# Two cross-attention layers with feed-forward blocks, the second with quantized weights

A Trainium2 kernel in Tile, and a series of changes to it. Each change is traced through the code, then its result is given.

The kernel keeps 1024 tokens in `xs` and runs two layers over them. Most float32 matmuls are done as three float32r products of high and low parts (`mm3`). Layer 0 runs as two interleaved generators, `A` and `B`. Layer 1 attention is a software pipeline of 64 units: `round_(n)` walks the list `ROUND`, in which a string runs the tasks registered under that kind and a pair runs a step on unit n plus an offset. Weights, keys, values and transposed tiles pass through DRAM and small rotating pools, while `int_dma` and `int_sub` turn integer feed-forward weights into float tiles `wint`. The framework's dependency tracking places the semaphores and gives out slots, and inside `tc.manual_schedule()` the order of the code sets the order of the work.

## The inputs

The reference program's inputs, by name, type and shape:

~~~text
x: float32 [8, 128, 512]
ctx_4096: float32 [8, 128, 512]
mask_1x1xSxS2_ff0: float32 [1, 1, 128, 128]
L0_xattn_Wq: float32 [512, 512]
L0_xattn_bq: float32 [512]
L0_xattn_Wk: float32 [512, 512]
L0_xattn_bk: float32 [512]
L0_ffn_W: float32 [512, 512]
L0_ffn_b: float32 [512]
L0_ffn_A: float32 [64, 512]
L0_ffn_B: float32 [512, 64]
L0_ffn_gate_w: float32 [4, 512]
L0_ffn_gate_b: float32 [4]
L1_xattn_q_proj_w: float32 [4096, 512]
L1_xattn_k_proj_w: float32 [1024, 512]
L1_xattn_v_proj_w: float32 [1024, 512]
L1_xattn_o_proj_w: float32 [512, 4096]
L1_xattn_q_norm_w: float32 [128]
L1_xattn_k_norm_w: float32 [128]
L1_ffn_gate_w: int32 [512, 1792]
L1_ffn_gate_z: int32 [4, 1792]
L1_ffn_gate_s: float32 [4, 1792]
L1_ffn_up_w: int32 [512, 1792]
L1_ffn_up_z: int32 [4, 1792]
L1_ffn_up_s: float32 [4, 1792]
L1_ffn_down_w: int32 [1792, 512]
L1_ffn_down_z: int32 [14, 512]
L1_ffn_down_s: float32 [14, 512]
~~~

## The kernel

This version passes the check below.

~~~python
import math
from contextlib import ExitStack, nullcontext
import concourse.bass as bass
import concourse.tile as tile
from concourse import mybir
from concourse.masks import make_identity
from concourse._compat import with_exitstack
F32 = mybir.dt.float32
F32R = mybir.dt.float32r
I32 = mybir.dt.int32
AF = mybir.ActivationFunctionType
ALU = mybir.AluOpType
AX = mybir.AxisListType
PSUM = bass.MemoryType.PSUM
P = 128
D = 512
KT = D // P
NB = 8
HB = 4
TOK = HB * P
NG = 8
NREP = 4
HD = 128
SQ = 32
NQ = P // SQ
IC = 1792
NI = IC // P
LN_EPS = 1e-5
RMS_EPS = 1e-5
def f32(ap):
    return ap.bitcast(F32)
@with_exitstack
def tile_layers(ctx: ExitStack, tc: tile.TileContext, t, out: bass.AP):
    nc = tc.nc
    def pool(stack, name, bufs, space=None, side="left"):
        kw = {"side": side}
        if space is not None:
            kw["space"] = space
        return stack.enter_context(tc.tile_pool(name=name, bufs=bufs, reuse_waits="tile", **kw))
    const = pool(ctx, "const", 1)
    stage = pool(ctx, "stage", 3)
    small = pool(ctx, "small", 3)
    big = pool(ctx, "big", 2)
    dram = ctx.enter_context(tc.tile_pool(name="dram", bufs=1, space=bass.MemoryType.DRAM))
    ident = const.tile([P, P], F32, name="ident")
    make_identity(nc, ident)
    nhalf = const.tile([P, 16], F32, name="nhalf")
    nc.vector.memset(nhalf, -0.5)
    def split_pool(h, lo, src):
        nc.gpsimd.tensor_scalar(h, src, 1.0, 1.0, ALU.mult, ALU.mult)
        nc.gpsimd.tensor_tensor(lo, src, f32(h), ALU.subtract)
    def split_fast(h, lo, src):
        nc.scalar.copy(h, src)
        nc.vector.tensor_tensor(lo, src, f32(h), ALU.subtract)
    def load_split(dram_ap, h, lo, split, n=D):
        s = stage.tile([P, D], F32, name="wstage")
        nc.sync.dma_start(s[:, :n], dram_ap)
        split(h, lo, s[:, :n])
    def mm3(o, ah, al, bh, bl, start, stop):
        nc.tensor.matmul(o, ah, bl, start=start, stop=False)
        nc.tensor.matmul(o, ah, bh, start=False, stop=False)
        nc.tensor.matmul(o, al, bh, start=False, stop=stop)
    def layernorm_stats(x):
        st = small.tile([P, 6], F32, name="bnst")
        nc.vector.bn_stats(st, x)
        mv = small.tile([P, 2], F32, name="mv")
        nc.vector.bn_aggr(mv, st)
        rstd = small.tile([P, 1], F32, name="rstd")
        nc.gpsimd.tensor_scalar(rstd, mv[:, 1:2], 1.0, LN_EPS, ALU.mult, ALU.add)
        nc.gpsimd.tensor_tensor(rstd, rstd, nhalf[:, 0:1], ALU.pow)
        return mv, rstd
    def layernorm_x(x, stats=None):
        mv, rstd = stats or layernorm_stats(x)
        xn = stage.tile([P, D], F32, name="xn", bufs=2)
        nc.vector.tensor_scalar(xn, x, mv[:, 0:1], rstd, ALU.subtract, ALU.mult)
        return xn
    def layernorm_t(xn, nh, nl, cols, ps_tr, extra=None, tag="tr"):
        tp = ps_tr.tile([P, KT, P], F32, name=tag)
        for k in range(KT):
            nc.tensor.transpose(tp[:, k, :], xn[:, k * P : (k + 1) * P], ident)
        nc.scalar.copy(nh[:, :, cols], tp)
        nc.vector.tensor_tensor(nl[:, :, cols], tp, f32(nh[:, :, cols]), ALU.subtract)
        if extra is not None:
            nc.scalar.copy(extra[:, :, cols], tp)
    def layernorm_T(hf, ps_tr, extra=None):
        nh = big.tile([P, KT, TOK], F32R, name="xnT_h")
        nl = big.tile([P, KT, TOK], F32R, name="xnT_l")
        for b in range(HB):
            layernorm_t(layernorm_x(xs[hf][:, b, :]), nh, nl, slice(b * P, (b + 1) * P), ps_tr, extra)
        return nh, nl
    xs = [const.tile([P, HB, D], F32, name=f"xs{hf}") for hf in range(2)]
    NE = 5
    LAG = 3
    skv = ctx.enter_context(ExitStack())
    cpool = pool(skv, "cpool", 1, side="right")
    kvp = pool(skv, "kvp", 2, side="right")
    s0 = ctx.enter_context(ExitStack())
    w0 = pool(s0, "w0", 1)
    l0 = pool(s0, "l0", 1)
    cTh = [cpool.tile([P, KT, TOK], F32R, name=f"cT_h{hf}") for hf in range(2)]
    cTl = [cpool.tile([P, KT, TOK], F32R, name=f"cT_l{hf}") for hf in range(2)]
    def load_ctxT(hf, split):
        for k in range(KT):
            load_split(
                t["ctxT"][k * P : (k + 1) * P, hf * TOK : (hf + 1) * TOK],
                cTh[hf][:, k, :], cTl[hf][:, k, :], split,
            )
    ps_kv = pool(skv, "ps_kv", 3, PSUM, "right")
    sln = skv.enter_context(ExitStack())
    ps_tr = pool(sln, "ps_tr", 2, PSUM, "right")
    ps_s = pool(s0, "ps_s", 1, PSUM)
    ps_mm = pool(s0, "ps_mm", 2, PSUM)
    wts = {}
    def tile_w0(nm):
        wts[nm] = tuple(
            w0.tile([P, KT, D], F32R, name=("wq0_" if nm == "WqT" else "wkf0_") + p) for p in "hl"
        )
    tile_w0("WqT")
    tile_w0("WkT")
    def load_w0(nm, split):
        h, lo = wts[nm]
        for k in range(KT):
            load_split(t[nm][k * P : (k + 1) * P, :], h[:, k, :], lo[:, k, :], split)
    bq_sb = w0.tile([P, KT], F32, name="bq_sb")
    bk_sb = w0.tile([P, KT], F32, name="bk_sb")
    b0 = w0.tile([P, D], F32, name="b0")
    gb = w0.tile([P, 4], F32, name="gb")
    ag = w0.tile([P, KT, P], F32, name="ag")
    bTh, bTl = (w0.tile([P, D], F32R, name=f"bT_{p}") for p in "hl")
    nc.vector.memset(ag[:, :, 68:128], 0.0)
    scale0 = 1.0 / math.sqrt(D)
    def proj_T(w, src, bias, dst):
        for j in range(KT):
            ps = ps_mm.tile([P, TOK], F32, name="mm")
            cols = slice(j * P, (j + 1) * P)
            for k in range(KT):
                mm3(
                    ps, w[0][:, k, cols], w[1][:, k, cols], src[0][:, k, :], src[1][:, k, :],
                    k == 0, k == KT - 1,
                )
            nc.scalar.activation(dst[:, j, :], ps, AF.Identity, bias=bias[:, j : j + 1])
    def layer0(hf):
        xt = xs[hf]
        xn = layernorm_T(hf, ps_tr)
        kT = l0.tile([P, KT, TOK], F32, name="k0T", bufs=2)
        proj_T(wts["WkT"], (cTh[hf], cTl[hf]), bk_sb, kT)
        yield
        qT = l0.tile([P, KT, TOK], F32, name="qx", bufs=2)
        proj_T(wts["WqT"], xn, bq_sb, qT)
        yield
        sp = ps_s.tile([P, HB, P], F32, name="s")
        for b in range(HB):
            cols = slice(b * P, (b + 1) * P)
            for j in range(KT):
                nc.tensor.matmul(
                    sp[:, b, :], qT[:, j, cols], kT[:, j, cols], start=(j == 0), stop=(j == KT - 1)
                )
        nm = small.tile([P, HB], F32, name="nm")
        nc.vector.tensor_reduce(nm, sp, AX.X, ALU.max, negate=True)
        nms = l0.tile([P, HB], F32, name="nms")
        nc.vector.tensor_scalar(nms, nm, scale0, None, ALU.mult)
        pr = l0.tile([P, HB, P], F32, name="p0")
        sm = small.tile([P, HB], F32, name="sm")
        for b in range(HB):
            nc.scalar.activation(
                pr[:, b, :], sp[:, b, :], AF.Exp, bias=nms[:, b : b + 1], scale=scale0,
                accum_out=sm[:, b : b + 1],
            )
        rs = small.tile([P, HB], F32, name="rs")
        nc.vector.reciprocal(rs, sm)
        yield
        tp = ps_tr.tile([P, HB, P], F32, name="tr")
        for b in range(HB):
            nc.tensor.transpose(tp[:, b, :], pr[:, b, :], ident)
        pTh = l0.tile([P, HB, P], F32R, name="p0T")
        pTl = l0.tile([P, HB, P], F32, name="p0").bitcast(F32R)
        nc.scalar.copy(pTh, tp)
        nc.vector.tensor_tensor(pTl, tp, f32(pTh), ALU.subtract)
        for b in range(HB):
            ch, cl = (l0.tile([P, D], F32R, name=f"cn_{p}", bufs=1) for p in "hl")
            load_split(t["ctx"][hf * HB + b], ch, cl, split_pool)
            ps = ps_mm.tile([P, D], F32, name="mm")
            mm3(ps, pTh[:, b, :], pTl[:, b, :], ch, cl, True, True)
            nc.vector.scalar_tensor_tensor(
                xt[:, b, :], ps, rs[:, b : b + 1], xt[:, b, :], ALU.mult, ALU.add
            )
        yield
        xf = l0.tile([P, KT, TOK], F32, name="qx", bufs=2)
        nh, nl = layernorm_T(hf, ps_tr, xf)
        for b in range(HB):
            nc.gpsimd.tensor_tensor(xt[:, b, :], xt[:, b, :], b0, ALU.add)
        yield
        agp = ps_s.tile([P, HB, P], F32, name="s")
        for b in range(HB):
            cols = slice(b * P, (b + 1) * P)
            for k in range(KT):
                nc.tensor.matmul(
                    agp[:, b, :], xf[:, k, cols], ag[:, k, :], start=(k == 0), stop=(k == KT - 1)
                )
        gs = l0.tile([P, HB, 4], F32, name="gs")
        nc.vector.tensor_tensor(
            gs, agp[:, :, 64:68], gb.unsqueeze(1).to_broadcast([P, HB, 4]), ALU.add
        )
        gm = l0.tile([P, HB], F32, name="gm")
        nc.vector.tensor_reduce(gm, gs, AX.X, ALU.max)
        ge = l0.tile([P, HB, 4], F32, name="ge")
        nc.vector.tensor_tensor(ge, gs, gm.unsqueeze(2).to_broadcast([P, HB, 4]), ALU.subtract)
        nc.scalar.activation(ge, ge, AF.Exp)
        gsum = l0.tile([P, HB], F32, name="gsum")
        nc.vector.tensor_reduce(gsum, ge, AX.X, ALU.add)
        nc.vector.reciprocal(gsum, gsum)
        nc.vector.tensor_tensor(ge, ge, gsum.unsqueeze(2).to_broadcast([P, HB, 4]), ALU.mult)
        top = l0.tile([P, HB], F32, name="top")
        nc.vector.tensor_reduce(top, ge, AX.X, ALU.max)
        rtop = l0.tile([P, HB], F32, name="rtop")
        nc.vector.reciprocal(rtop, top)
        fac = l0.tile([P, HB, 4], F32, name="fac")
        nc.vector.tensor_tensor(fac[:, :, 0], top, rtop, ALU.mult)
        hi = l0.tile([P, HB, 4], F32, name="ghi")
        lo_ = l0.tile([P, HB, 4], F32, name="glo")
        nc.vector.tensor_copy(hi[:, :, 3], gs[:, :, 3])
        nc.vector.tensor_tensor(hi[:, :, 2], gs[:, :, 2], gs[:, :, 3], ALU.max)
        nc.vector.tensor_tensor(hi[:, :, 1], gs[:, :, 1], hi[:, :, 2], ALU.max)
        nc.vector.tensor_copy(lo_[:, :, 1], gs[:, :, 0])
        nc.vector.tensor_tensor(lo_[:, :, 2], gs[:, :, 1], lo_[:, :, 1], ALU.max)
        nc.vector.tensor_tensor(lo_[:, :, 3], gs[:, :, 2], lo_[:, :, 2], ALU.max)
        nc.vector.tensor_tensor(fac[:, :, 1:4], hi[:, :, 1:4], lo_[:, :, 1:4], ALU.is_gt)
        nc.vector.tensor_tensor(
            fac[:, :, 1:4], fac[:, :, 1:4], fac[:, :, 0:1].to_broadcast([P, HB, 3]), ALU.mult
        )
        hm = l0.tile([P, HB, P], F32, name="p0")
        for j, (a, z) in enumerate(((0, 8), (8, 16), (16, 32), (32, 64))):
            nc.vector.tensor_tensor(
                hm[:, :, 64 + a : 64 + z], agp[:, :, a:z], fac[:, :, j : j + 1].to_broadcast([P, HB, z - a]),
                ALU.mult,
            )
        nc.scalar.copy(hm[:, :, 0:64].bitcast(F32R), hm[:, :, 64:128])
        nc.vector.tensor_tensor(
            hm[:, :, 64:128].bitcast(F32R), hm[:, :, 64:128], hm[:, :, 0:64], ALU.subtract
        )
        yield
        tp = ps_tr.tile([P, HB, P], F32, name="tr")
        for b in range(HB):
            nc.tensor.transpose(tp[:, b, :], hm[:, b, :], ident)
        hmT = l0.tile([P, HB, P], F32R, name="p0T")
        nc.scalar.copy(hmT, tp)
        wh, wl = wts["WT"]
        for b in range(HB):
            cols = slice(b * P, (b + 1) * P)
            ps = ps_mm.tile([P, D], F32, name="mm")
            for k in range(KT):
                mm3(ps, nh[:, k, cols], nl[:, k, cols], wh[:, k, :], wl[:, k, :], k == 0, False)
            nc.tensor.matmul(ps, hmT[:, b, :], bTl, start=False, stop=False)
            nc.tensor.matmul(ps, hmT[:, b, :], bTh, start=False, stop=True)
            nc.vector.tensor_tensor(xt[:, b, :], ps, xt[:, b, :], ALU.add)
    wk_st, cT_st = (l0.tile([P, KT, TOK], F32, name="qx", bufs=2) for _ in range(2))
    wq_st = l0.tile([P, KT, TOK], F32, name="k0T", bufs=2)
    for k in range(KT):
        rows = slice(k * P, (k + 1) * P)
        nc.sync.dma_start(cT_st[:, k, :], t["ctxT"][rows, 0:TOK])
        nc.sync.dma_start(wk_st[:, k, :], t["WkT"][rows, :])
    for b in range(HB):
        nc.sync.dma_start(xs[0][:, b, :], t["x"][b])
    nc.sync.dma_start(bk_sb, t["bk"])
    nc.sync.dma_start(bq_sb, t["bq"])
    for k in range(KT):
        nc.sync.dma_start(wq_st[:, k, :], t["WqT"][k * P : (k + 1) * P, :])
    h, lo = wts["WkT"]
    for k in range(KT):
        split_fast(cTh[0][:, k, :], cTl[0][:, k, :], cT_st[:, k, :])
        split_fast(h[:, k, :], lo[:, k, :], wk_st[:, k, :])
    h, lo = wts["WqT"]
    for k in range(KT):
        (split_pool if k > 1 else split_fast)(h[:, k, :], lo[:, k, :], wq_st[:, k, :])
    A, B = layer0(0), layer0(1)
    next(A)
    load_ctxT(1, split_pool)
    for b in range(HB):
        nc.sync.dma_start(xs[1][:, b, :], t["x"][HB + b])
    nc.sync.dma_start(b0, t["ffn_b"].to_broadcast([P, D]))
    nc.sync.dma_start(gb, t["gate_b"].to_broadcast([P, 4]))
    nc.sync.dma_start(ag[:, :, 0:64], t["AT"].rearrange("(k p) r -> p k r", p=P))
    nc.sync.dma_start(ag[:, :, 64:68], t["gwT"].rearrange("(k p) r -> p k r", p=P))
    bs = stage.tile([P, D], F32, name="wstage")
    nc.sync.dma_start(bs[0:64, :], t["BT"])
    nc.sync.dma_start(bs[64:128, :], t["BT"])
    split_pool(bTh, bTl, bs)
    next(B)
    next(A)
    tile_w0("WT")
    load_w0("WT", split_pool)
    next(B)
    done = False
    order = [A, B]
    while order:
        for it in list(order):
            try:
                next(it)
            except StopIteration:
                order.remove(it)
    def rms_factor(ssq, n, kind):
        ms = small.tile([P, 4], F32, name="ms" + kind)
        nc.gpsimd.tensor_scalar(ms[:, :n], ssq, 1.0 / HD, RMS_EPS, ALU.mult, ALU.add)
        r = small.tile([P, 4], F32, name="rr" + kind)
        nc.gpsimd.tensor_tensor(r[:, :n], ms[:, :n], nhalf[:, :n], ALU.pow)
        return r
    wqn = const.tile([P, HD], F32, name="wqn")
    wkn = const.tile([P, HD], F32, name="wkn")
    nc.sync.dma_start(wqn, t["qnw"].to_broadcast([P, HD]))
    nc.sync.dma_start(wkn, t["knw"].to_broadcast([P, HD]))
    nc.vector.scalar_tensor_tensor(wkn, wkn, 1.0 / math.sqrt(HD), wqn, ALU.mult, ALU.mult)
    kT_d, v_d = {}, {}
    for g in range(NG):
        for hf in range(2):
            kT_d[g, hf] = dram.tile([P, NQ, HB * SQ], F32, name=f"kT_d{g}_{hf}")
            v_d[g, hf] = dram.tile([2, P, HB * HD], F32, name=f"v_d{g}_{hf}")
    kvw, kvo = {}, {}
    def kv_load(g):
        wst = kvw[g] = kvp.tile([P, KT, 2 * HD], F32, name="wkv", bufs=1)
        nc.sync.dma_start(wst, t["kvT"][g].rearrange("(k p) n -> p k n", p=P))
    def kv_cut(g):
        wst = kvw[g]
        wh, wl = kvw[g] = tuple(kvp.tile([P, KT, 2 * HD], F32R, name=f"wkv_{p}") for p in "hl")
        for k in range(KT):
            split_fast(wh[:, k, :], wl[:, k, :], wst[:, k, :])
    def kv_part(g, hf, b0_):
        wh, wl = kvw[g]
        if b0_ == 0:
            kvo[g, hf] = (
                kvp.tile([P, HB, HD], F32, name="kn", bufs=1),
                kvp.tile([P, HB, HD], F32R, name="vh"),
                kvp.tile([P, HB, HD], F32R, name="vl"),
            )
        kn, vh, vl = kvo[g, hf]
        ps = ps_kv.tile([P, 2, 2 * HD], F32, name="kv")
        for i in range(2):
            cols = slice((b0_ + i) * P, (b0_ + i + 1) * P)
            for k in range(KT):
                mm3(
                    ps[:, i, :], cTh[hf][:, k, cols], cTl[hf][:, k, cols], wh[:, k, :], wl[:, k, :],
                    k == 0, k == KT - 1,
                )
        ssq = small.tile([P, 2], F32, name="kssq")
        for i in range(2):
            junk = small.tile([P, HD], F32, name="junk", bufs=2)
            nc.scalar.activation(junk, ps[:, i, 0:HD], AF.Square, accum_out=ssq[:, i : i + 1])
        bs = slice(b0_, b0_ + 2)
        nc.scalar.copy(vh[:, bs, :], ps[:, :, HD:])
        nc.vector.tensor_tensor(vl[:, bs, :], ps[:, :, HD:], f32(vh[:, bs, :]), ALU.subtract)
        rk = rms_factor(ssq, 2, "k")
        for i in range(2):
            nc.vector.scalar_tensor_tensor(
                kn[:, b0_ + i, :], ps[:, i, 0:HD], rk[:, i : i + 1], wkn, ALU.mult, ALU.mult
            )
    def kv_out(g, hf):
        kn, vh, vl = kvo.pop((g, hf))
        nc.sync.dma_start(v_d[g, hf][0], f32(vh).rearrange("p b d -> p (b d)"))
        nc.sync.dma_start(v_d[g, hf][1], f32(vl).rearrange("p b d -> p (b d)"))
        kb = kvp.tile([P, NQ, HB, SQ], F32, name="kT", bufs=1)
        nc.vector.transpose(
            kb.rearrange("p j b a -> p b j a"), kn.rearrange("p b (j c) -> p b j c", c=SQ)
        )
        nc.sync.dma_start(kT_d[g, hf], kb.rearrange("p j b a -> p j (b a)"))
    def kv_group(g):
        kv_load(g)
        kv_cut(g)
        for hf in range(2):
            for b0_ in (0, 2):
                kv_part(g, hf, b0_)
            kv_out(g, hf)
    for g in range(4):
        kv_group(g)
    s0.close()
    sg_sb = const.tile([P, NI, KT], F32, name="sg_sb")
    su_sb = const.tile([P, NI, KT], F32, name="su_sb")
    sd_sb = const.tile([P, KT, NI], F32, name="sd_sb")
    l1s = ctx.enter_context(ExitStack())
    pst = pool(l1s, "pst", 5)
    pk = pool(l1s, "pk", 2)
    wk = pool(l1s, "wk", 2)
    pwq = pool(l1s, "pwq", 7)
    pv = pool(l1s, "pv", 2)
    ppr = pool(l1s, "ppr", 2)
    mask_sb = wk.tile([P, NQ, P], F32, name="mask_sb", bufs=1)
    MS = ("gate", "up", "down")
    zc = wk.tile([P, len(MS), NI, D // SQ], F32, name="zc", bufs=1)
    ps_q = pool(l1s, "ps_q", 2, PSUM)
    blocks = [(g, hf) for g in range(NG - 2) for hf in range(2)]
    blocks += [(NG - 2, 0), (NG - 1, 0), (NG - 1, 1), (NG - 2, 1)]
    wsets, wset = [], []
    for j, (g, hf) in enumerate(blocks):
        if j == 0 or blocks[j - 1][0] != g:
            wsets.append((g, HB * j))
        wset.append(len(wsets) - 1)
    NU = NG * NB
    xn1 = []
    wq, wo, kTt, vht, vlt = ({} for _ in range(5))
    qps, qss, rqs, qbs, pbs, q_d, p_d, qTs, sps, nms, sms, prs, tps, pTs, avs, aTs, pos = ({} for _ in range(17))
    staged = {}
    def load_dma(kind, v, k):
        g = wsets[v][0]
        w = staged[kind, v, k] = pst.tile([P, D], F32, name="wst")
        if kind == "q":
            src = t["qpT"][k * P : (k + 1) * P, g * D : (g + 1) * D]
        else:
            src = t["opT"][(g * NREP + k) * HD : (g * NREP + k + 1) * HD, :]
        nc.sync.dma_start(w, src)
    def wo_tiles():
        return tuple(pwo.tile([P, D], F32R, name=f"wo_{p}") for p in "hl")
    def load_cut(kind, v, k):
        h, lo = wo_tiles() if kind == "o" else (pwq.tile([P, D], F32R, name=f"wq_{p}") for p in "hl")
        src = staged.pop((kind, v, k))
        nc.scalar.copy(h, src)
        (nc.gpsimd if v else nc.vector).tensor_tensor(lo, src, f32(h), ALU.subtract)
        (wq if kind == "q" else wo)[v, k] = (h, lo)
    def k_load(g, hf):
        kTt[g, hf] = pk.tile([P, NQ, HB, SQ], F32, name="kT")
        nc.sync.dma_start(
            kTt[g, hf].rearrange("p i b a -> p i (b a)"), kT_d[g, hf].rearrange("(i c) j e -> (c j) i e", c=SQ)
        )
    def v_load(g, hf):
        for i, (d, p) in enumerate(((vht, "h"), (vlt, "l"))):
            d[g, hf] = pv.tile([P, HB, HD], F32R, name=f"v{p}")
            nc.sync.dma_start(
                f32(d[g, hf]).rearrange("p b d -> p (b d)"), v_d[g, hf][i].rearrange("(j c) e -> c j e", j=NQ)
            )
    def q_mm(u, ks):
        j, i = divmod(u, HB)
        v, cols = wset[j], slice(i * P, (i + 1) * P)
        nh, nl = xn1[blocks[j][1]]
        if ks[0] == 0:
            qps[u] = ps_q.tile([P, D], F32, name="mm")
        for k in ks:
            mm3(qps[u], nh[:, k, cols], nl[:, k, cols], *wq[v, k], k == 0, k == KT - 1)
    def q_ssq(u):
        ssq = qss[u] = small.tile([P, NREP], F32, name="qssq")
        for r in range(NREP):
            junk = wk.tile([P, HD], F32, name="junkq", bufs=1)
            nc.scalar.activation(
                junk, qps[u][:, r * HD : (r + 1) * HD], AF.Square, accum_out=ssq[:, r : r + 1]
            )
    def q_rms(u):
        rqs[u] = rms_factor(qss.pop(u), NREP, "q")
    def q_turn(u):
        q = wk.tile([P, NREP, HD], F32, name="q", bufs=1)
        nc.vector.tensor_tensor(
            q, qps.pop(u).rearrange("p (r d) -> p r d", d=HD),
            rqs.pop(u).unsqueeze(2).to_broadcast([P, NREP, HD]), ALU.mult,
        )
        qb = qbs[u] = wk.tile([P, NQ, NREP, SQ], F32, name="qb", bufs=1)
        nc.vector.transpose(
            qb.rearrange("p j r a -> p r j a"), q.rearrange("p r (j c) -> p r j c", c=SQ)
        )
    def write(src, name):
        d = dram.tile([P, NQ, NREP * SQ], F32, name=name)
        nc.sync.dma_start(d, src.rearrange("p j i a -> p j (i a)"))
        return d
    def read(dst, d):
        nc.sync.dma_start(dst, d.rearrange("(i c) j e -> (c j) i e", c=SQ))
    def q_write(u):
        q_d[u] = write(qbs.pop(u), f"q_d{u}")
    def q_read(u):
        qTs[u] = wk.tile([P, NQ, NREP * SQ], F32, name="qT", bufs=6)
        read(qTs[u], q_d[u])
    def s_mm(u):
        j, i = divmod(u, HB)
        sp = sps[u] = ps_s.tile([P, NQ, P], F32, name="s")
        for r in range(NQ):
            nc.tensor.matmul(
                sp[:, r, :], qTs[u][:, r, :], kTt[blocks[j]][:, :, i, :], start=True, stop=True
            )
    def s_max(u):
        sp = sps[u]
        nc.vector.tensor_tensor(sp, sp, mask_sb, ALU.add)
        nms[u] = small.tile([P, NQ], F32, name="nm")
        nc.vector.tensor_reduce(nms[u], sp, AX.X, ALU.max, negate=True)
    def s_exp(u):
        pr = prs[u] = ppr.tile([P, NQ, P], F32, name="pr")
        sm = sms[u] = small.tile([P, NQ], F32, name="sm")
        for r in range(NQ):
            nc.scalar.activation(
                pr[:, r, :], sps[u][:, r, :], AF.Exp, bias=nms[u][:, r : r + 1], accum_out=sm[:, r : r + 1]
            )
    def s_norm(u):
        rs = small.tile([P, NQ], F32, name="rs")
        nc.vector.reciprocal(rs, sms[u])
        pr = prs[u]
        nc.gpsimd.tensor_tensor(pr, pr, rs.unsqueeze(2).to_broadcast([P, NQ, P]), ALU.mult)
    def p_turn(u):
        pb = pbs[u] = wk.tile([P, NQ, NQ, SQ], F32, name="pb", bufs=1)
        nc.vector.transpose(
            pb.rearrange("p j i a -> p i j a"), prs.pop(u).rearrange("p i (j c) -> p i j c", c=SQ)
        )
    def p_write(u):
        p_d[u] = write(pbs.pop(u), f"p_d{u}")
    def p_read(u):
        tps[u] = wk.tile([P, NREP, P], F32, name="pT")
        read(tps[u], p_d[u])
    def p_cut(u):
        ph, pl = pTs[u] = tuple(pat.tile([P, NREP, P], F32R, name=f"pT_{p}") for p in "hl")
        nc.scalar.copy(ph, tps[u])
        nc.gpsimd.tensor_tensor(pl, tps[u], f32(ph), ALU.subtract)
    def av_mm(u):
        j, i = divmod(u, HB)
        av = avs[u] = ps_o.tile([P, NQ, P], F32, name="o")
        vh, vl = vht[blocks[j]][:, i, :], vlt[blocks[j]][:, i, :]
        ph, pl = pTs[u]
        nc.tensor.matmul(av, vl, ph, start=True, stop=False)
        nc.tensor.matmul(av, vh, ph, start=False, stop=False)
        nc.tensor.matmul(av, vh, pl, start=False, stop=True)
    def av_cut(u):
        ah, al = aTs[u] = tuple(pat.tile([P, NREP, P], F32R, name=f"aT_{p}") for p in "hl")
        nc.scalar.copy(ah, avs[u])
        nc.vector.tensor_tensor(al, avs[u], f32(ah), ALU.subtract)
    def o_mm(u):
        j, i = divmod(u, HB)
        ah, al = aTs[u]
        po = pos[u] = ps_o.tile([P, D], F32, name="o")
        for r in range(NREP):
            mm3(po, ah[:, r, :], al[:, r, :], *wo[wset[j], r], r == 0, r == NREP - 1)
    def o_add(u):
        j, i = divmod(u, HB)
        x = xs[blocks[j][1]][:, i, :]
        nc.vector.tensor_tensor(x, pos[u], x, ALU.add)
    wint = {
        (m, c): dram.tile([P, D], F32, name=f"wint_{m}{c}") for m in ("gate", "up", "down") for c in range(NI)
    }
    def int_dma(m, c):
        wi = staged[m, c] = wk.tile([P, NREP, P], F32, name="qT", bufs=6).bitcast(I32).rearrange("p r c -> p (r c)")
        nc.sync.dma_start(wi, t[m + "_w"][c * P : (c + 1) * P, :])
    def int_sub(m, c):
        z = wk.tile([P, NREP, HD], F32, name="q", bufs=1).rearrange("p r d -> p (r d)")
        nc.vector.transpose(
            z.rearrange("p (b a) -> p b a", a=SQ),
            zc[:, MS.index(m), c, :].unsqueeze(2).to_broadcast([P, D // SQ, SQ]),
        )
        wi = staged.pop((m, c))
        wf = wi.bitcast(F32)
        nc.scalar.copy(wf, wi)
        nc.gpsimd.tensor_tensor(wi.bitcast(F32R), wf, z, ALU.subtract)
        nc.sync.dma_start(wint[m, c], wi.bitcast(F32))
    early, et = {}, {}
    def spare(p):
        return pwq.tile([P, D], F32R, name=f"wq_{p}")
    def early_w(m, c):
        et[m, c] = spare("h" if m == "gate" else "l")
        nc.sync.dma_start(f32(et[m, c]), wint[m, c])
    def early_unit(m, g, c):
        i = len(fill)
        p, n = {"q": (ps_q, "mm"), "s": (ps_s, "s"), "t": (ps_tr, "tr"), "o": (ps_o, "o")}[BANKS[-1 - i]]
        ps = p.tile([P, D], F32, name=n)
        nh, nl = xn2[0]
        w = et[m, c][:, g * P : (g + 1) * P]
        nc.tensor.matmul(ps, w, nl[:, g, :], start=True, stop=False)
        nc.tensor.matmul(ps, w, nh[:, g, :], start=False, stop=True)
        s = (sg_sb if m == "gate" else su_sb)[:, c, g : g + 1]
        if g % 2 == 0:
            et[m, c, g] = wk.tile([P, NREP, P], F32, name="qT", bufs=6).rearrange("p r c -> p (r c)")
            nc.scalar.activation(et[m, c, g], ps, AF.Copy, scale=s)
        else:
            d = et[m, c, g - 1]
            if m == "gate" and g == 1:
                a2 = wk.tile([P, NREP, P], F32, name="qT", bufs=6).rearrange("p r c -> p (r c)")
                nc.scalar.activation(a2, ps, AF.Copy, scale=s)
                nc.gpsimd.tensor_tensor(d, d, a2, ALU.add)
            else:
                nc.vector.scalar_tensor_tensor(d, ps, s, d, ALU.mult, ALU.add)
    def early_sum(m, c):
        nc.gpsimd.tensor_tensor(et[m, c, 0], et[m, c, 0], et[m, c, 2], ALU.add)
    def early_gate(c):
        th = early[c] = fth.tile([P, TOK], F32, name="the")
        nc.scalar.activation(th, et["gate", c, 0], AF.Tanh, scale=0.5)
        nc.vector.scalar_tensor_tensor(th, th, 1.0, et["gate", c, 0], ALU.add, ALU.mult)
    def early_up(c):
        th = early[c]
        nc.vector.scalar_tensor_tensor(th, th, 0.5, et["up", c, 0], ALU.mult, ALU.mult)
    tasks = {}
    def at(n, kind, fn, *a):
        tasks.setdefault((n, kind), []).append((fn, a))
    for v, (g, u0) in enumerate(wsets):
        for k in range(KT):
            if v > 1:
                at(u0 - 13 + k, "load", load_dma, "q", v, k)
                at(u0 - 11 + k, "cut", load_cut, "q", v, k)
            if v:
                at(u0 - 6 + k, "load", load_dma, "o", v, k)
                at(u0 - 4 + k, "cut", load_cut, "o", v, k)
    for k, (i, j) in enumerate(((-7, -6), (-6, -5), (-5, -4), (-2, 0))):
        at(i, "load", load_dma, "q", 1, k)
        at(j, "cut", load_cut, "q", 1, k)
        at(k // 2 - 3, "load", load_dma, "o", 0, k)
        at(k // 2 - 1, "cut", lambda k=k: split_fast(*wo[0, k], staged.pop(("o", 0, k))))
    for j, (g, hf) in enumerate(blocks[1:], 1):
        at(HB * j - 6, "load", k_load, g, hf)
        at(HB * j - 5, "load", v_load, g, hf)
    for i in range(3 * NI):
        m, c = MS[i % 3], i // 3
        at(i * 4 // 3, "int", int_dma, m, c)
        at(i * 4 // 3 + 1, "sub", int_sub, m, c)
    for c in range(NE):
        for m in ("gate", "up"):
            at(NU - 8 + c, "load", early_w, m, c)
    fill = [(m, g, c) for c in range(NE) for m in ("gate", "up") for g in range(KT)]
    later = []
    def fillers(count):
        for _ in range(count):
            m, g, c = fill.pop(0)
            early_unit(m, g, c)
            for it in later:
                it[0] -= 1
            while later and later[0][0] <= 0:
                later.pop(0)[1]()
            if g == KT - 1:
                later.append([1, lambda m=m, c=c: early_sum(m, c)])
                later.append([4, lambda m=m, c=c: (early_gate if m == "gate" else early_up)(c)])
    def norm_x(b):
        xnb[b] = layernorm_x(xs[b // HB][:, b % HB, :], xst[b])
    def norm_turn(b):
        hf, i = divmod(b, HB)
        if i == 0:
            xn2[hf] = tuple(big.tile([P, KT, TOK], F32R, name=f"xnT_{p}") for p in "hl")
        layernorm_t(xnb[b], *xn2[hf], slice(i * P, (i + 1) * P), ps_tr)
    FILL = {}
    for n, m in zip(range(NU - 7, NU), (4, 4, 4, 4, 4, 4, 2)):
        FILL[n, s_exp] = m
    BANKS = "tqst" "tqtq" "tqtq" "tqsq" "tsqt" "sqsq" "sq" "sqsqtoqsto" "otot"
    xn2, xnb, xst = {}, {}, {}
    norms = {}
    for b in range(NB):
        norms[NU - (3 if b < HB else 1) * HB + b % HB] = b
    ROUND = [
        "load", "kv", (6, q_rms), (1, p_cut), (3, s_mm), (7, q_mm, range(KT)), "cut", (3, s_max), "int",
        (5, q_read), (3, s_exp), (6, q_turn), (6, q_write), (2, p_read), (3, s_norm), (1, av_mm), "sub",
        (3, p_turn), (3, p_write), (1, av_cut), (7, q_ssq), (0, o_mm), (0, o_add),
    ]
    def round_(n):
        for it in ROUND:
            if isinstance(it, str):
                for fn, a in tasks.get((n, it), []):
                    fn(*a)
            elif 0 <= n + it[0] < NU:
                it[1](n + it[0], *it[2:])
            if it[1] is q_turn and n - 1 in norms:
                norm_x(norms[n - 1])
            if it[1] is s_exp and n - 2 in norms:
                norm_turn(norms[n - 2])
            if not isinstance(it, str):
                fillers(FILL.get((n, it[1]), 0))
        if n in norms:
            b = norms[n]
            xst[b] = layernorm_stats(xs[b // HB][:, b % HB, :])
    nc.sync.dma_start(sg_sb, t["gsT"].rearrange("(c p) g -> p c g", p=P))
    nc.sync.dma_start(su_sb, t["usT"].rearrange("(c p) g -> p c g", p=P))
    nc.sync.dma_start(sd_sb, t["dsT"].rearrange("(c p) g -> p c g", p=P))
    for i in range(NQ):
        nc.sync.dma_start(zc[i * SQ : (i + 1) * SQ].bitcast(I32).rearrange("p m c b -> p (m c b)"), t["zc"])
    nc.vector.tensor_copy(zc, zc.bitcast(I32))
    for k in range(KT):
        load_dma("q", 0, k)
    xn1.extend(layernorm_T(hf, ps_tr) for hf in range(2))
    sln.close()
    ps_s = pool(l1s, "ps_s1", 2, PSUM)
    for k in range(KT):
        load_cut("q", 0, k)
    for r in range(NREP):
        nc.sync.dma_start(mask_sb[r * SQ : (r + 1) * SQ], t["mask"].rearrange("(i a) c -> a i c", a=SQ))
    for g in range(4, NG - 2):
        kv_group(g)
    k_load(*blocks[0])
    v_load(*blocks[0])
    kv_load(NG - 2)
    kv_cut(NG - 2)
    kv_load(NG - 1)
    with tc.manual_schedule():
        def kv(n, g, hf, *b0s):
            for b0_ in b0s:
                at(n, "kv", kv_part, g, hf, b0_)
            if 2 in b0s:
                at(n, "kv", kv_out, g, hf)
        kv(-7, NG - 2, 0, 0, 2)
        at(-7, "cut", kv_cut, NG - 1)
        kv(-6, NG - 2, 1, 0, 2)
        kv(-5, NG - 1, 0, 0, 2)
        kv(-4, NG - 1, 1, 0)
        kv(-3, NG - 1, 1, 2)
        for n in range(-7, NU):
            if n == -1:
                skv.close()
                fth = pool(ctx, "fth", NE, side="right")
                pwo = pool(l1s, "pwo", 8, side="right")
                pat = pool(l1s, "pat", 2, side="right")
                ps_tr = pool(l1s, "ps_tr1", 2, PSUM)
                ps_o = pool(l1s, "ps_o", 2, PSUM)
                for k in range(KT):
                    wo[0, k] = wo_tiles()
            round_(n)
        norm_turn(NB - 2)
        fillers(3)
        norm_x(NB - 1)
        fillers(len(fill) - 4)
        norm_turn(NB - 1)
        fillers(len(fill))
        while later:
            later.pop(0)[1]()
    l1s.close()
    fw = pool(ctx, "fw", 3)
    fa = pool(ctx, "fa", 1)
    fh = pool(ctx, "fh", LAG)
    fp = pool(ctx, "fp", 2, side="right")
    ps_f = pool(ctx, "ps_f", 4, PSUM)
    acc = fa.tile([P, KT, 2, TOK], F32, name="acc")
    def weights(m, c):
        wf = fw.tile([P, D], F32R, name=f"wf_{m}")
        nc.sync.dma_start(f32(wf), wint[m, c])
        return wf
    def unit(eng, wf, g, rhs, s, dst, first, hs=(0, 1)):
        ps = ps_f.tile([P, 2, TOK], F32, name="f")
        w = wf[:, g * P : (g + 1) * P]
        for hf in hs:
            rh, rl = rhs(hf)
            nc.tensor.matmul(ps[:, hf, :], w, rl, start=True, stop=False)
            nc.tensor.matmul(ps[:, hf, :], w, rh, start=False, stop=True)
        sl = slice(hs[0], hs[-1] + 1)
        ps, dst = ps[:, sl, :], dst[:, sl, :]
        if first:
            nc.scalar.activation(dst, ps, AF.Copy, scale=s)
        elif eng == "A":
            a2 = fa.tile([P, 2, TOK], F32, name="tmp", bufs=2)[:, sl, :]
            nc.scalar.activation(a2, ps, AF.Copy, scale=s)
            nc.gpsimd.tensor_tensor(dst, dst, a2, ALU.add)
        else:
            nc.vector.scalar_tensor_tensor(dst, ps, s, dst, ALU.mult, ALU.add)
    def late(c):
        return nc.vector if c == ORDER[-1] else nc.gpsimd
    hts, wfs, gu, ths = {}, {}, {}, {}
    def up_unit(m, g, c):
        s_sb = sg_sb if m == "gate" else su_sb
        if g == 0:
            wfs[m] = weights(m, c)
        a = 0 if c == ORDER[-1] else g - g % 2
        if g == a:
            gu[m, g] = fp.tile([P, 2, TOK], F32, name=f"{m}{g}", bufs=2)
        unit(
            "V", wfs[m], g, lambda hf: (xn2[hf][0][:, g, :], xn2[hf][1][:, g, :]),
            s_sb[:, c, g : g + 1], gu[m, a], g == a, (1,) if c < NE else (0, 1),
        )
    def part(ap, c):
        return ap[:, 1:, :] if c < NE else ap
    def merge(m, c):
        a, b = (part(gu[m, g], c) for g in (0, 2))
        late(c).tensor_tensor(a, a, b, ALU.add)
    def silu(c):
        ga = part(gu["gate", 0], c)
        ths[c] = fh.tile([P, 2, TOK], F32, name="th", bufs=3)
        th = part(ths[c], c)
        nc.scalar.activation(th, ga, AF.Silu)
    def gated(c):
        th = hts[c] = ths.pop(c)
        nc.vector.tensor_tensor(part(th, c), part(th, c), part(gu["up", 0], c), ALU.mult)
    def cast(c):
        th = hts[c]
        hh, hl = (fh.tile([P, 2, TOK], F32R, name=f"h_{p}") for p in "hl")
        if c < NE and c != ORDER[-1]:
            nc.scalar.copy(hh[:, 0, :], early[c])
        nc.scalar.copy(part(hh, c), part(th, c))
        hts[c] = (th, hh, hl)
    def rest(c):
        th, hh, hl = hts[c]
        if c < NE and c != ORDER[-1]:
            late(c).tensor_tensor(hl[:, 0, :], early[c], f32(hh[:, 0, :]), ALU.subtract)
        late(c).tensor_tensor(part(hl, c), part(th, c), part(f32(hh), c), ALU.subtract)
    def on_act(c):
        i = ORDER.index(c)
        return (1,3) if i==11 else (3,)
    def down_unit(o, c, hs=None, eng=None):
        if o == 0 and hs != (1,):
            wfs["down", c] = weights("down", c)
        hh, hl = first_h if hs == (0,) else hts[c][1:]
        if eng is None:
            eng = "A" if o in on_act(c) else "V"
        unit(
            eng, wfs["down", c], o, lambda hf: (hh[:, hf, :], hl[:, hf, :]),
            sd_sb[:, o, c : c + 1], acc[:, o], c == ORDER[0], hs or (0, 1),
        )
    first_h = []
    def first_half():
        c = ORDER[-1]
        first_h.extend(fh.tile([P, 1, TOK], F32R, name=f"h1_{p}", bufs=1) for p in "hl")
        nc.scalar.copy(first_h[0][:, 0, :], early[c])
        nc.gpsimd.tensor_tensor(first_h[1][:, 0, :], early[c], f32(first_h[0][:, 0, :]), ALU.subtract)
    ORDER = [c for i in range(NE - 1) for c in (NE + i, i + 1)] + list(range(2 * NE - 1, NI)) + [0]
    DOWN = {i: (i - LAG,) for i in range(LAG, NI + LAG)}
    def emit(seq, i):
        c = ORDER[i] if i < NI else NI
        for it in seq.split():
            k, j = it[0], it[1:]
            if k in "gu" and c < NI:
                m = "gate" if k == "g" else "up"
                merge(m, c) if j == "m" else up_unit(m, int(j), c)
            elif k == "a":
                down_unit(int(j), ORDER[-1], (0,))
            elif k == "d":
                for p in DOWN.get(i, ()):
                    down_unit(int(j), ORDER[p])
            elif k in "SHCL" and c < NI:
                {"S": silu, "H": gated, "C": cast, "L": rest}[k](c)
    for i in range(NI - 1):
        if i == NI - 6:
            first_half()
        a = f"a{i - NI + 5} " if i >= NI - 5 else ""
        emit(f"g0 d0 g2 g1 u0 g3 gm d1 u2 {a}u1 d3 d2 u3 um S" + (" H C L" if i < NI - 2 else ""), i)
    ET = mybir.EngineType
    with tc.manual_schedule(engines={ET.PE, ET.DVE, ET.Activation, ET.Pool}):
        c = ORDER[-1]
        p = iter([(o, ORDER[i]) for i in range(NI - 1 - LAG, NI - 1) for o in range(KT)])
        def downs(engs):
            for e in engs:
                down_unit(*next(p), eng=e)
        up_unit("gate", 0, c)
        up_unit("gate", 1, c)
        downs("A")
        up_unit("gate", 2, c)
        up_unit("gate", 3, c)
        gated(ORDER[-2])
        downs("A")
        up_unit("up", 0, c)
        silu(c)
        cast(ORDER[-2])
        rest(ORDER[-2])
        up_unit("up", 1, c)
        downs("V")
        up_unit("up", 2, c)
        up_unit("up", 3, c)
        downs("V")
        gated(c)
        cast(c)
        downs("AV")
        rest(c)
        downs("VAVVAV")
        for o, e in zip(range(KT), "VAVV"):
            down_unit(o, c, (1,), e)
        for hf in range(2):
            xt = xs[hf]
            for b in range(0, HB, 2):
                tp = ps_f.tile([P, 2, TOK], F32, name="f")
                for i in range(2):
                    cols = slice((b + i) * P, (b + i + 1) * P)
                    for o in range(KT):
                        nc.tensor.transpose(tp[:, i, o * P : (o + 1) * P], acc[:, o, hf, cols], ident)
                for i in range(2):
                    nc.vector.tensor_tensor(xt[:, b + i, :], tp[:, i, :], xt[:, b + i, :], ALU.add)
                    nc.sync.dma_start(out[hf * HB + b + i], xt[:, b + i, :])
def kernel(**inputs):
    import numpy as np
    import concourse.bacc as bacc
    from concourse.bass_utils import run_bass_kernel_spmd
    g = {k: np.asarray(v) for k, v in inputs.items()}
    kp = g["L1_xattn_k_proj_w"].T.reshape(D, NG, HD)
    vp = g["L1_xattn_v_proj_w"].T.reshape(D, NG, HD)
    lay = {
        "x": g["x"],
        "ctx": g["ctx_4096"],
        "ctxT": g["ctx_4096"].reshape(NB * P, D).T,
        "mask": g["mask_1x1xSxS2_ff0"].reshape(P, P),
        "WqT": g["L0_xattn_Wq"].T,
        "WkT": g["L0_xattn_Wk"].T,
        "bq": g["L0_xattn_bq"].reshape(KT, P).T,
        "bk": g["L0_xattn_bk"].reshape(KT, P).T,
        "WT": g["L0_ffn_W"].T,
        "ffn_b": g["L0_ffn_b"].reshape(1, D),
        "AT": g["L0_ffn_A"].T,
        "BT": g["L0_ffn_B"].T,
        "gwT": g["L0_ffn_gate_w"].T,
        "gate_b": g["L0_ffn_gate_b"].reshape(1, 4),
        "qpT": g["L1_xattn_q_proj_w"].T,
        "kvT": np.concatenate([kp, vp], axis=2).transpose(1, 0, 2),
        "opT": g["L1_xattn_o_proj_w"].T,
        "qnw": g["L1_xattn_q_norm_w"].reshape(1, HD),
        "knw": g["L1_xattn_k_norm_w"].reshape(1, HD),
        "gate_w": g["L1_ffn_gate_w"].reshape(KT, P, NI, P).transpose(2, 1, 0, 3).reshape(NI * P, D),
        "gsT": g["L1_ffn_gate_s"].T,
        "up_w": g["L1_ffn_up_w"].reshape(KT, P, NI, P).transpose(2, 1, 0, 3).reshape(NI * P, D),
        "usT": g["L1_ffn_up_s"].T,
        "down_w": g["L1_ffn_down_w"],
        "dsT": g["L1_ffn_down_s"].T,
    }
    zs = [g[f"L1_ffn_{m}_z"].reshape(KT, NI, P).transpose(1, 0, 2).reshape(NI, D) for m in ("gate", "up")]
    zs.append(g["L1_ffn_down_z"])
    lay["zc"] = np.stack(zs).reshape(3, NI, D // SQ, SQ).transpose(3, 0, 1, 2).reshape(SQ, 3 * NI * D // SQ)
    lay = {k: np.ascontiguousarray(v) for k, v in lay.items()}
    nc = bacc.Bacc("TRN2", target_bir_lowering=False, num_devices=1)
    aps, arrays = {}, {}
    for k, a in lay.items():
        arrays[f"in_{k}"] = a
        aps[k] = nc.dram_tensor(f"in_{k}", a.shape, mybir.dt.from_np(a.dtype), kind="ExternalInput").ap()
    o = nc.dram_tensor("out_0", (NB, P, D), F32, kind="ExternalOutput").ap()
    with tile.TileContext(nc, schedule_with_timeline_sim=True) as tc:
        tile_layers(tc, aps, o)
    r = run_bass_kernel_spmd(nc, [arrays], core_ids=[0])
    return r.results[0]["out_0"]
~~~

## The check

Each version is built for the chip and then run in the instruction-level simulator with its race detector on. The run must end, and the outputs must be finite and agree with the reference within bounds. A version can fail by a data race (a PSUM bank conflict among them), a semaphore race, a deadlock, NaN or inf, wrong values, a read of memory that it has not written, or a refusal by the build. The simulator fills memory that was never written with NaN and refuses most reads of bytes that still belong to an earlier tile. Tile gives a tile its slot at its first write; tiles of one tag take their slots in the order in which the code first writes them, while other ready work may be reordered; a deadlock over slots is found when the kernel is built.

## Change 1, to the kernel above

This one passes the check and is taken as given; a later change starts from it.

~~~diff
--- before.py
+++ after.py
@@ -538,7 +538,9 @@
         wf = wi.bitcast(F32)
         nc.scalar.copy(wf, wi)
         nc.gpsimd.tensor_tensor(wi.bitcast(F32R), wf, z, ALU.subtract)
-        nc.sync.dma_start(wint[m, c], wi.bitcast(F32))
+        staged[m, c] = wf
+    def int_store(m, c):
+        nc.sync.dma_start(wint[m, c], staged.pop((m, c)))
     early, et = {}, {}
     def spare(p):
         return pwq.tile([P, D], F32R, name=f"wq_{p}")
@@ -577,17 +579,15 @@
     tasks = {}
     def at(n, kind, fn, *a):
         tasks.setdefault((n, kind), []).append((fn, a))
-    for v, (g, u0) in enumerate(wsets):
-        for k in range(KT):
-            if v > 1:
-                at(u0 - 13 + k, "load", load_dma, "q", v, k)
-                at(u0 - 11 + k, "cut", load_cut, "q", v, k)
-            if v:
-                at(u0 - 6 + k, "load", load_dma, "o", v, k)
-                at(u0 - 4 + k, "cut", load_cut, "o", v, k)
-    for k, (i, j) in enumerate(((-7, -6), (-6, -5), (-5, -4), (-2, 0))):
-        at(i, "load", load_dma, "q", 1, k)
-        at(j, "cut", load_cut, "q", 1, k)
+    cuts = {("q", 1): (-6, -5, -4, 0), ("q", 8): (45, 48, 51, 52), ("o", 6): (44, 45, 46, 47), ("o", 7): (48, 49, 50, 51)}
+    order = []
+    for v, (g, u0) in enumerate(wsets[1:], 1):
+        for kind, n0 in (("q", u0 - 11), ("o", u0 - 7)):
+            order += [(n, kind, v, k) for k, n in enumerate(cuts.get((kind, v), range(n0, n0 + KT)))]
+    for n, kind, v, k in sorted(order):
+        at(n, "cut", load_cut, kind, v, k)
+        at(max(n - 2, -7), "load", load_dma, kind, v, k)
+    for k in range(KT):
         at(k // 2 - 3, "load", load_dma, "o", 0, k)
         at(k // 2 - 1, "cut", lambda k=k: split_fast(*wo[0, k], staged.pop(("o", 0, k))))
     for j, (g, hf) in enumerate(blocks[1:], 1):
@@ -597,6 +597,7 @@
         m, c = MS[i % 3], i // 3
         at(i * 4 // 3, "int", int_dma, m, c)
         at(i * 4 // 3 + 1, "sub", int_sub, m, c)
+        at(i * 4 // 3 + 2, "store", int_store, m, c)
     for c in range(NE):
         for m in ("gate", "up"):
             at(NU - 8 + c, "load", early_w, m, c)
@@ -622,16 +623,16 @@
         layernorm_t(xnb[b], *xn2[hf], slice(i * P, (i + 1) * P), ps_tr)
     FILL = {}
     for n, m in zip(range(NU - 7, NU), (4, 4, 4, 4, 4, 4, 2)):
-        FILL[n, s_exp] = m
-    BANKS = "tqst" "tqtq" "tqtq" "tqsq" "tsqt" "sqsq" "sq" "sqsqtoqsto" "otot"
+        FILL[n, o_mm] = m
+    BANKS = "qtqs" "qtqs" "qtqs" "qtqs" "qtqs" "qsqs" "qs" "sqsqtoqsto" "otot"
     xn2, xnb, xst = {}, {}, {}
     norms = {}
     for b in range(NB):
         norms[NU - (3 if b < HB else 1) * HB + b % HB] = b
     ROUND = [
-        "load", "kv", (6, q_rms), (1, p_cut), (3, s_mm), (7, q_mm, range(KT)), "cut", (3, s_max), "int",
-        (5, q_read), (3, s_exp), (6, q_turn), (6, q_write), (2, p_read), (3, s_norm), (1, av_mm), "sub",
-        (3, p_turn), (3, p_write), (1, av_cut), (7, q_ssq), (0, o_mm), (0, o_add),
+        "load", "int", (0, av_cut), "kv", (6, q_rms), (1, p_cut), (3, s_mm), (7, q_mm, range(KT)), "cut",
+        (5, q_read), "store", (2, p_read), (3, s_max), (3, s_exp), (6, q_turn), (6, q_write), (3, s_norm),
+        (7, q_ssq), "sub", (0, o_mm), (1, av_mm), (3, p_turn), (3, p_write), (0, o_add),
     ]
     def round_(n):
         for it in ROUND:
@@ -679,10 +680,11 @@
                 at(n, "kv", kv_out, g, hf)
         kv(-7, NG - 2, 0, 0, 2)
         at(-7, "cut", kv_cut, NG - 1)
-        kv(-6, NG - 2, 1, 0, 2)
-        kv(-5, NG - 1, 0, 0, 2)
-        kv(-4, NG - 1, 1, 0)
-        kv(-3, NG - 1, 1, 2)
+        kv(-6, NG - 2, 1, 0)
+        kv(-5, NG - 2, 1, 2)
+        kv(-4, NG - 1, 0, 0)
+        kv(-3, NG - 1, 0, 2)
+        kv(-2, NG - 1, 1, 0, 2)
         for n in range(-7, NU):
             if n == -1:
                 skv.close()
~~~

## Change 2, to the kernel above

~~~diff
--- before.py
+++ after.py
@@ -577,17 +577,15 @@
     tasks = {}
     def at(n, kind, fn, *a):
         tasks.setdefault((n, kind), []).append((fn, a))
-    for v, (g, u0) in enumerate(wsets):
-        for k in range(KT):
-            if v > 1:
-                at(u0 - 13 + k, "load", load_dma, "q", v, k)
-                at(u0 - 11 + k, "cut", load_cut, "q", v, k)
-            if v:
-                at(u0 - 6 + k, "load", load_dma, "o", v, k)
-                at(u0 - 4 + k, "cut", load_cut, "o", v, k)
-    for k, (i, j) in enumerate(((-7, -6), (-6, -5), (-5, -4), (-2, 0))):
-        at(i, "load", load_dma, "q", 1, k)
-        at(j, "cut", load_cut, "q", 1, k)
+    cuts = {("q", 1): (-6, -5, -4, 0), ("q", 8): (45, 48, 51, 52), ("o", 6): (44, 45, 46, 47), ("o", 7): (48, 49, 50, 51)}
+    order = []
+    for v, (g, u0) in enumerate(wsets[1:], 1):
+        for kind, n0 in (("q", u0 - 11), ("o", u0 - 7)):
+            order += [(n, kind, v, k) for k, n in enumerate(cuts.get((kind, v), range(n0, n0 + KT)))]
+    for n, kind, v, k in sorted(order):
+        at(n, "cut", load_cut, kind, v, k)
+        at(max(n - 2, -7), "load", load_dma, kind, v, k)
+    for k in range(KT):
         at(k // 2 - 3, "load", load_dma, "o", 0, k)
         at(k // 2 - 1, "cut", lambda k=k: split_fast(*wo[0, k], staged.pop(("o", 0, k))))
     for j, (g, hf) in enumerate(blocks[1:], 1):
~~~

The change builds the `load_dma` and `load_cut` tasks from one list sorted by cut round, with explicit rounds for four weight sets and each load at most two rounds before its cut. Two things are to be checked: whether the five `wst` slots of `pst` are freed by cuts that never wait on a later load, and whether each `wq_` and `wo_` slot has had its last `q_mm` or `o_mm` before its reuse.

`"load"` precedes `"cut"` in `ROUND`, so the `wst` tiles live at a load are those cut in that round and the next two. Rounds 1 to 43 have one cut each, which makes three tiles. Rounds 44 and 45 have two each, which makes five with 43 or 46. Only round -1 asks for six: two cuts in -1, three in 0, and `("o", 1, 0)`. That load waits for the first `split_fast` of round -1. The work ahead of this cut is fed by transfers issued in earlier rounds, so nothing waits behind the blocked load.

Each `wq_` tag has seven slots. For k = 3, set v reuses k = 0 of set v-1, whose last `q_mm` is in round u0-8, before `"cut"` of that round; set 8 does so in 52. Other k reuse set v-2: `q_mm(51)` in 44 precedes set 8's cut in 45. Each `wo_` tag has eight slots, so set v reuses set v-2: `o_mm(47)` precedes the cut in 48, and `o_mm(51)` the cut in 53. Each last reader is issued before the reuse.

Verdict: it passes the check.

Result: the version passed the check.

## Change 3, to the kernel above

~~~diff
--- before.py
+++ after.py
@@ -409,9 +409,7 @@
         return tuple(pwo.tile([P, D], F32R, name=f"wo_{p}") for p in "hl")
     def load_cut(kind, v, k):
         h, lo = wo_tiles() if kind == "o" else (pwq.tile([P, D], F32R, name=f"wq_{p}") for p in "hl")
-        src = staged.pop((kind, v, k))
-        nc.scalar.copy(h, src)
-        (nc.gpsimd if v else nc.vector).tensor_tensor(lo, src, f32(h), ALU.subtract)
+        (split_pool if v else split_fast)(h, lo, staged.pop((kind, v, k)))
         (wq if kind == "q" else wo)[v, k] = (h, lo)
     def k_load(g, hf):
         kTt[g, hf] = pk.tile([P, NQ, HB, SQ], F32, name="kT")
@@ -535,9 +533,7 @@
             zc[:, MS.index(m), c, :].unsqueeze(2).to_broadcast([P, D // SQ, SQ]),
         )
         wi = staged.pop((m, c))
-        wf = wi.bitcast(F32)
-        nc.scalar.copy(wf, wi)
-        nc.gpsimd.tensor_tensor(wi.bitcast(F32R), wf, z, ALU.subtract)
+        nc.vector.tensor_tensor(wi.bitcast(F32R), wi, z, ALU.subtract)
         nc.sync.dma_start(wint[m, c], wi.bitcast(F32))
     early, et = {}, {}
     def spare(p):
~~~

The change makes `load_cut` call `split_pool` for later weight sets and `split_fast` for the first, and has `int_sub` subtract `z` directly from the integer tile on the vector engine. Two things are to be checked: whether `tensor_tensor` converts int32 `wi` beside float32 `z` correctly while writing float32r over the same bytes, and whether `split_pool` finishes each `h` and `lo` before `q_mm` and `o_mm` read them.

`wi` is an int32 view of 512 elements per partition, `z` is float32, and `wi.bitcast(F32R)` covers the same bytes element for element. The Trainium skill's page "VectorE: DVE Perf Modes" says that the engine computes in fp32 and converts integer operands, exactly below 2^24. It gives `tensor_tensor` no mode above 2×_1P, which needs 16-bit data. These 4-byte operands therefore run one element per cycle: element i is read before its result is written, and no later read touches it. The DMA into `wint[m, c]` reads that output and so waits for it.

`split_pool` writes `h` with `nc.gpsimd.tensor_scalar` and reads it in `nc.gpsimd.tensor_tensor`. Both cover the same 128 partitions, so each Q7 core reads only what it wrote. For v > 1 the last `wq` cut is in round u0-8 and `q_mm(u0)` in u0-7; for set 1 they are in rounds 0 and 1. The `wo` cuts of these sets end in u0-1, before `o_mm(u0)`. The matmuls name these tiles as operands, so they wait for GpSimd's writes.

Verdict: it passes the check.

Result: the version passed the check.

## Change 4, on top of change 1

~~~diff
--- before.py
+++ after.py
@@ -630,9 +630,9 @@
     for b in range(NB):
         norms[NU - (3 if b < HB else 1) * HB + b % HB] = b
     ROUND = [
-        "load", "int", (0, av_cut), "kv", (6, q_rms), (1, p_cut), (3, s_mm), (7, q_mm, range(KT)), "cut",
-        (5, q_read), "store", (2, p_read), (3, s_max), (3, s_exp), (6, q_turn), (6, q_write), (3, s_norm),
-        (7, q_ssq), "sub", (0, o_mm), (1, av_mm), (3, p_turn), (3, p_write), (0, o_add),
+        "load", "kv", (6, q_rms), (1, p_cut), (3, s_mm), (7, q_mm, range(KT)), "cut", (3, s_max), "int",
+        (5, q_read), (3, s_exp), (6, q_turn), (6, q_write), (2, p_read), (3, s_norm), (1, av_mm), "sub",
+        (3, p_turn), (3, p_write), (1, av_cut), (7, q_ssq), (0, o_mm), (0, o_add),
     ]
     def round_(n):
         for it in ROUND:
~~~

The change replaces the order of steps in `ROUND`, placing `av_cut` in the round of its `av_mm` and moving `s_max`, `av_mm` and the task kinds. Two things are to be checked: whether the two `ps_o` slots still turn over with the fillers placed at `o_mm`, and whether `ROUND` runs every registered task, so that each `wint` tile is written before `early_w` or `weights` reads it.

In the new `ROUND` the `ps_o` slots go to `av_mm(n+1)` and then `o_mm(n)`. `av_mm(n+1)` takes the slot of `av_mm(n)`, which `av_cut(n)` read in round n-1. `o_mm(n)` takes that of `o_mm(n-1)`, which `o_add(n-1)` read in round n-1. The 26 fillers after `o_mm` in rounds 57 to 63 name only `q`, `t` and `s`. Both slots turn over.

`round_` runs a task only if its kind is a string in `ROUND`. The version it starts from registers `int_store` by `at(i * 4 // 3 + 2, "store", int_store, m, c)`. The new list holds `"load"`, `"kv"`, `"cut"`, `"int"` and `"sub"`, and no `"store"`.

`int_sub` ends with `staged[m, c] = wf`; the write `nc.sync.dma_start(wint[m, c], staged.pop((m, c)))` stands in `int_store` alone. So none of the 42 `wint` tiles is ever written. In round 56 `early_w("gate", 0)` is the first reader. It copies unwritten DRAM into the weights, and the simulator has filled that memory with NaN.

Verdict: it produces NaN or inf.

Result: the version produced NaN or inf.

~~~text
NonfiniteError: wint_gate0_1915 has 65536 nan elements, 100%
~~~
